# A change to a kernel

A Trainium2 kernel in raw Bass. Each change is traced through the code before it is run; then its result is given, and at the end why.

## The inputs

From the reference program:

~~~python
kernel_name = 'mk_adaln_ffn_d1_seqx_r4_6548fc'
_drawn_inputs = setup_inputs
def setup_inputs(seed: int=0):
    np.random.seed(seed)
    _w = jnp.asarray
    def _rec_inputs():
        import jax
        import jax.numpy as jnp
        _rk = jax.random.key(seed)
        x = -0.000125 + 0.9999 * jax.random.normal(jax.random.fold_in(_rk, 1), (2, 1024, 256), jnp.float32)
        _lenS = 1024 - jax.random.randint(jax.random.fold_in(_rk, 7), (2,), 0, max(1, 1024 // 4) + 1, jnp.int32)
        _lenS2 = 1024 - jax.random.randint(jax.random.fold_in(_rk, 8), (2,), 0, max(1, 1024 // 4) + 1, jnp.int32)
        cond_512 = 0.00782532 + 1.00527 * jax.random.normal(jax.random.fold_in(_rk, 11), (2, 128), jnp.float32)
        return (x, cond_512)
    x, cond_512 = _rec_inputs()
    def _L0_cond_setup():
        import jax, jax.numpy as jnp
        import numpy as np
        IN_DIM = 256
        OUT_DIM = 256
        MU_DIM = 128
        K = 30
        key = jax.random.key(seed)
        k1, k2, k3, k4, k5 = jax.random.split(key, 5)
        B, S = (16, 512)
        x = jax.random.normal(k1, (B, S, IN_DIM), dtype=jnp.float32)
        mu = jax.random.normal(k2, (B, MU_DIM), dtype=jnp.float32)
        W_dec = jax.random.normal(k3, (MU_DIM, (IN_DIM + 1) * K), dtype=jnp.float32) / np.sqrt(MU_DIM)
        b_dec = jax.random.normal(k4, ((IN_DIM + 1) * K,), dtype=jnp.float32) * 0.01
        V = jax.random.normal(k5, (K, OUT_DIM), dtype=jnp.float32) / np.sqrt(K)
        return {'x': x, 'mu': mu, 'W_dec': W_dec, 'b_dec': b_dec, 'V': V}
    _L0_cond_all = _L0_cond_setup()
    _L0_cond_in = {k: v for k, v in _L0_cond_all.items() if k in ('W_dec', 'b_dec', 'V')}
    del _L0_cond_all
    def _L0_ffn_setup():
        import jax, jax.numpy as jnp
        import numpy as np
        E = 8
        K = 2
        D = 256
        H = 256
        B, T = (2, 256)
        key = jax.random.key(seed)
        ks = jax.random.split(key, 6)
        s = 0.02
        return {'x': jax.random.normal(ks[0], (B, T, D), dtype=jnp.float32), 'gate_w': jax.random.normal(ks[1], (E, D), dtype=jnp.float32) * s, 'lb_bias': jnp.zeros((E,), dtype=jnp.float32), 'w1': jax.random.normal(ks[2], (E, H, D), dtype=jnp.float32) * s, 'w2': jax.random.normal(ks[3], (E, D, H), dtype=jnp.float32) * s, 'cfc': jax.random.normal(ks[4], (H, D), dtype=jnp.float32) * s, 'cproj': jax.random.normal(ks[5], (D, H), dtype=jnp.float32) * s}
    _L0_ffn_all = _L0_ffn_setup()
    _L0_ffn_in = {k: v for k, v in _L0_ffn_all.items() if k in ('gate_w', 'lb_bias', 'w1', 'w2', 'cfc', 'cproj')}
    del _L0_ffn_all
    return {'x': x, 'cond_512': cond_512, 'L0_cond_W_dec': _L0_cond_in['W_dec'], 'L0_cond_b_dec': _L0_cond_in['b_dec'], 'L0_cond_V': _L0_cond_in['V'], 'L0_ffn_gate_w': _L0_ffn_in['gate_w'], 'L0_ffn_lb_bias': _L0_ffn_in['lb_bias'], 'L0_ffn_w1': _L0_ffn_in['w1'], 'L0_ffn_w2': _L0_ffn_in['w2'], 'L0_ffn_cfc': _L0_ffn_in['cfc'], 'L0_ffn_cproj': _L0_ffn_in['cproj']}
def setup_inputs(seed=0):
    import zlib
    import numpy as np
    out = dict(_drawn_inputs(seed))
    spreads = {'L0_ffn_lb_bias': (0.0, 0.294)}
    factors = {'L0_cond_b_dec': 2.934}
    for name, (base, spread) in spreads.items():
        noise = np.random.default_rng([zlib.crc32(name.encode()), seed]).standard_normal(out[name].shape)
        drawn = base * np.exp(spread * noise) if base else spread * noise
        out[name] = jnp.asarray(drawn.astype(out[name].dtype))
    for name, factor in factors.items():
        out[name] = (out[name] * factor).astype(out[name].dtype)
    return out
~~~

## The kernel

This version passes the check below. Parts that the changes do not touch are left out, as marked.

~~~python
from contextlib import ExitStack
import concourse.bass as bass
from concourse import mybir
F32 = mybir.dt.float32
F32R = mybir.dt.float32r
F16 = mybir.dt.float16
I32 = mybir.dt.int32
ALU = mybir.AluOpType
ACT = mybir.ActivationFunctionType
X_AXIS = mybir.AxisListType.X
P = 128
BATCH, SEQ, D = 2, 1024, 256
N = BATCH * SEQ
E, H = 8, 256
MU, RANK = 128, 30
KD = D // P
CH = 512
NC = N // CH
CT = CH // P
G = 2
GN = N // G
GJ = GN // P
GC = NC // G
GT = (2 * GN + E * (P - 1)) // P
NT = G * GT
NQ = NT // 2
RING = 3
WCH = 6
WK = RANK // WCH
STAGE = 4
EW = KD * H + KD * D
BIG = 3.0e38
_WIDTHS = [("mu", BATCH), ("b_main", KD * RANK), ("gate", KD * E), ("lb", E), ("rank_score", E),
# ... lines 34 to 38 left out
PACK = _at
F16_TRI, F16_ONES, F16_IOTA, F16_TILE, F16_PACK = 0, P, 2 * P, 3 * P, 3 * P + GT + GT % 2
def build_moe(nc, small, small16, wdec, xT, xrows, experts, out):
    rows_dram = [nc.dram_tensor(f"cond_rows{g}", (GN, D), F32, kind="Internal").ap() for g in range(G)]
    y_dram = [nc.dram_tensor(f"expert_rows{g}", ((GT + 1) * P, D), F32, kind="Internal").ap() for g in range(G)]
# ... lines 44 to 46 left out
    with ExitStack() as ctx:
        def sb(name, shape, dt=F32):
            return ctx.enter_context(nc.sbuf_tensor(name, shape, dt))
        def sem(name):
            return ctx.enter_context(nc.semaphore(name))
# ... lines 52 to 82 left out
        slot = sb("slot", [P, 2, GJ])
# ... lines 84 to 101 left out
        at += RING * 2 * D
        y_sb = wreg[:, at:at + RING * 2 * D].rearrange("p (r t d) -> p r t d", r=RING, t=2)
        fin_xo = xo[:, :, :, :].rearrange("p c k n -> p (c k n)")
        fin_at = N // P * D
        fin_fit = (RANK * (D + 1) - fin_at) // (2 * D)
        def fin(g, j, c):
            if g == 0:
                return fin_xo[:, (2 * j + c) * D:(2 * j + c + 1) * D]
            if j < fin_fit:
                return wreg[:, fin_at + (2 * j + c) * D:fin_at + (2 * j + c + 1) * D]
            return orow[:, j - fin_fit, c, :]
        def col(name, rows=P):
            return pack[0:rows, COL[name][0]:COL[name][1]]
        tri = pack16[:, F16_TRI:F16_TRI + P]
        ones = pack16[:, F16_ONES:F16_ONES + P]
# ... lines 117 to 119 left out
        bank = [ctx.enter_context(nc.psum_tensor(f"bank{i}", [P, 512], F32)) for i in range(8)]
        route_ps = bank[0:2]
        pair_ps = bank[2:4]
        cond_ps = bank[4:8]
        x_ps, z_ps, ht_ps, y_ps = bank[4:8]
        out_ps = bank[6:8]
        small_loaded = sem("small_loaded")
# ... lines 127 to 131 left out
        gathered = [sem(f"gathered{r}") for r in range(RING)]
        y_written = [sem(f"y_written{r}") for r in range(RING)]
        edge_written = sem("edge_written")
        fin_loaded = [sem(f"fin_loaded{j}") for j in range(GJ)]
# ... lines 136 to 146 left out
        xt_done = sem("xt_done")
        z_done = sem("z_done")
        htr_done = sem("htr_done")
        yps_done = sem("yps_done")
        x_hi = sem("x_hi")
        gate_hi = sem("gate_hi")
# ... lines 153 to 160 left out
        ht_hi = sem("ht_hi")
        y_copied = sem("y_copied")
        sigmoid_done = sem("sigmoid_done")
        x_lo = sem("x_lo")
        gate_lo = sem("gate_lo")
        u_ready = sem("u_ready")
        cw_lo = sem("cw_lo")
        bias_ready = sem("bias_ready")
        o_ready = sem("o_ready")
        o_lo = sem("o_lo")
        route_step = sem("route_step")
        lg_ready = sem("lg_ready")
        mask_ready = sem("mask_ready")
        onehot_ready = sem("onehot_ready")
        token_ready = sem("token_ready")
        squared = sem("squared")
        sh_lo = sem("sh_lo")
        xs_lo = sem("xs_lo")
        ht_lo = sem("ht_lo")
        acc_ready = sem("acc_ready")
        half_ready = sem("half_ready")
        out_ready = sem("out_ready")
        x_lo_pool = sem("x_lo_pool")
        w_lo = sem("w_lo")
        DVE_X = 2
        GAP = 2
        LAST = NQ - 1
        LOOPS = (NQ - 2 - 3) // RING
        PEELED = range(2 + RING * LOOPS, NQ)
        BOUNDARY = (GT - 1) // 2
        assert GT % 2 == 1 and 0 < LOOPS and NT % 2 == 0 and GJ * 2 * 256 == NC * KD * CH
        block = ctx.enter_context(nc.Block())
        @block.sync
        def _(sp):
            sp.dma_start(pack[:, :], small).then_inc(small_loaded, 16)
            sp.dma_start(pack16[:, :], small16).then_inc(small_loaded, 16)
            width = WK * (D + 1)
            for i in range(WCH):
                if i == WCH - 1:
                    sp.dma_start(xo[:, 0, :, :], xT[0]).then_inc(x_loaded[0], 16)
                sp.dma_start(wreg[:, i * width:(i + 1) * width],
                             wdec[:, i * width:(i + 1) * width]).then_inc(wdec_loaded[i], 16)
            for c in range(1, NC):
                sp.dma_start(xo[:, c, :, :], xT[c]).then_inc(x_loaded[c], 16)
            sp.wait_ge(decoded, 1)
            for n in range(E + 1):
                if n >= STAGE:
                    sp.wait_ge(w_hi, n - STAGE + 1)
                    sp.wait_ge(w_lo, n - STAGE + 1)
                e = (n + E) % (E + 1)
                sp.dma_start(stage[:, n % STAGE, :], experts[e]).then_inc(stage_loaded[n % STAGE], 16)
            sp.wait_ge(w_hi, E + 1)
            sp.wait_ge(w_lo, E + 1)
            sp.dma_start(acc, xrows_v).then_inc(xrows_loaded, 16)
            def write_y(g, q, r, n, written=None):
                sp.wait_ge(y_copied, n)
                sp.dma_start(y_v[g][bass.ds(q - g * BOUNDARY, 1)].rearrange("a p t d -> p (a t) d"),
                             y_sb[:, r, :, :]).then_inc(y_written[r] if written is None else written, 16)
            def write_all(g, first, end):
                loops = (end - first) // RING
                with sp.Fori(0, loops) as i:
                    for u in range(RING):
                        write_y(g, RING * i + (first + u), (first + u) % RING, RING * i + (first + u + 1))
                for q in range(first + RING * loops, end):
                    write_y(g, q, q % RING, q + 1)
            write_all(0, 0, BOUNDARY)
            write_y(1, BOUNDARY, BOUNDARY % RING, BOUNDARY + 1, edge_written)
            sp.wait_ge(edge_written, 16)
            write_y(0, BOUNDARY, BOUNDARY % RING, BOUNDARY + 1)
            write_all(1, BOUNDARY + 1, NQ)
            for g in range(G):
                for j in range(GJ):
                    sp.wait_ge(out_ready, g * GJ + j + 1)
                    t0 = (g * GJ + j) * P
                    sp.dma_start(out[t0:t0 + P, :], fin(g, j, 1)).then_inc(out_written, 16)
            sp.wait_ge(out_written, 16 * G * GJ)
        @block.gpsimd
        def _(pool):
            for c in range(DVE_X, NC):
                pool.wait_ge(x_hi, c + 1)
                nc.gpsimd.tensor_tensor(xo_lo[:, c, :, :], xo[:, c, :, :], xo_hi[:, c, :, :].bitcast(F32),
                                        ALU.subtract).then_inc(x_lo_pool, 1)
            for n in range(E + 1):
                e = (n + E) % (E + 1)
                pool.wait_ge(w_hi, n + 1)
                nc.gpsimd.tensor_tensor(w_hl[:, e, 1, :], stage[:, n % STAGE, :], w_hl[:, e, 0, :].bitcast(F32),
                                        ALU.subtract).then_inc(w_lo, 1)
            def writes(r, pairs):
                return 16 * len(range(r, pairs, RING))
            def gather_y(g, j):
                for c in range(2):
                    nc.gpsimd.indirect_dma_start(
                        out=fin(g, j, c), out_offset=None, in_=y_dram[g],
                        in_offset=bass.IndirectOffsetOnAxis(ap=slot_i[:, g, c, j:j + 1], axis=0),
                    ).then_inc(fin_loaded[j], 16)
            pending = [(0, j) for j in range(GJ)]
            for q in range(NQ):
                for t in range(2):
                    s = 2 * q + t
                    g = s // GT
                    if s % GT == 0:
                        pool.wait_ge(token_ready, g + 1)
                        for r in range(2):
                            pool.wait_ge(rows_written[g][r], 16 * (GJ // 4))
                    if t == 0 and q >= RING:
                        pool.wait_ge(xt_done, q - RING + 1)
                    nc.gpsimd.indirect_dma_start(
                        out=xs[:, q % RING, t, :], out_offset=None, in_=rows_dram[g],
                        in_offset=bass.IndirectOffsetOnAxis(ap=token_of[:, s:s + 1], axis=0),
                    ).then_inc(gathered[q % RING], 16)
                if q >= BOUNDARY + 6 and pending:
                    if pending[0] == (0, 0):
                        for r in range(RING):
                            pool.wait_ge(y_written[r], writes(r, BOUNDARY + 1))
                        pool.wait_ge(token_done, G)
                        pool.wait_ge(rows_done, G * GJ // 2)
                        pool.wait_ge(o_lo, NC)
                    for _ in range(2):
                        if pending:
                            gather_y(*pending.pop(0))
            while pending:
                gather_y(*pending.pop(0))
            for r in range(RING):
                pool.wait_ge(y_written[r], writes(r, NQ))
            for j in range(GJ):
                gather_y(1, j)
        @block.tensor
        def _(pe):
            mm = nc.tensor.matmul
            def split_product(dst, terms):
                last = None
                for n, ((s_hi, s_lo), (m_hi, m_lo)) in enumerate(terms):
                    mm(dst, s_hi, m_hi, start=(n == 0), stop=False)
                    mm(dst, s_hi, m_lo, start=False, stop=False)
                    last = mm(dst, s_lo, m_hi, start=False, stop=(n == len(terms) - 1))
                return last
            pe.wait_ge(small_loaded, 32)
            u_ps = route_ps[0][:, 0:KD * RANK * BATCH].rearrange("p (h k b) -> p h k b", h=KD, b=BATCH)
# ... lines 299 to 358 left out
            def rows(g):
                for n in range(g * GJ // 2, (g + 1) * GJ // 2):
                    if n < 2:
                        pe.wait_ge(cw_lo, n + 1)
                    else:
                        pe.wait_ge(rows_copied, n - 1)
                    for t in range(2):
                        c, tt = (2 * n + t) // CT, (2 * n + t) % CT
                        for k in range(KD):
                            last = nc.tensor.transpose(pair_ps[n % 2][:, t * D + k * P:t * D + (k + 1) * P],
                                                       xo[:, c, k, tt * P:(tt + 1) * P], ident)
                    last.then_inc(rows_done, 1)
            def counts(g):
                pe.wait_ge(mask_ready, g + 1)
                cnt = route_ps[g][:, 0:GJ * E]
                flat = mask16[:, g, :, :].rearrange("p j e -> p (j e)")
                mm(cnt, tri, flat, start=True, stop=False)
                for j in range(GJ - 1):
                    later = GJ - 1 - j
                    mm(route_ps[g][:, (j + 1) * E:GJ * E].rearrange("p (j e) -> p j e", e=E), ones,
                       mask16[:, g, j:j + 1, :].to_broadcast([P, later, E]),
                       start=False, stop=(j == GJ - 2))
                mm(route_ps[g][:, GJ * E:(GJ + 1) * E], ones, msum16[:, g, :],
                   start=True, stop=True).then_inc(counts_done, 1)
            def tokens(g):
                for n in range(2 * GJ):
                    pe.wait_ge(onehot_ready, g * (2 * GJ + 1) + n + 2)
                    last = mm(route_ps[g][:, 0:GT], oh_lane[:, n, :], oh_token[:, n, :],
                              start=(n == 0), stop=(n == 2 * GJ - 1))
                last.then_inc(token_done, 1)
            def w_part(e, part, layer, k, m=None):
                lo = layer * KD * H + k * D
                return w_hl[:, e, part, lo:lo + D] if m is None else w_hl[:, e, part, lo + m * P:lo + (m + 1) * P]
            def shared_first(c):
                if c == 0:
                    pe.wait_ge(w_hi, 1)
                    pe.wait_ge(w_lo, 1)
                pe.wait_ge(o_lo, c + 1)
                for m in range(KD):
                    n = KD * c + m
                    if n < 2:
                        pe.wait_ge(rows_copied, G * GJ // 2)
                    else:
                        pe.wait_ge(squared, (n - 1) if n < KD * GAP + 2 else (n - 1) + NQ)
                    terms = [((w_part(E, 0, 0, k, m), w_part(E, 1, 0, k, m)),
                              (xo_hi[:, c, k, :], xo_lo[:, c, k, :])) for k in range(KD)]
                    split_product(pair_ps[n % 2][:, :], terms).then_inc(sh1_done, 1)
            def shared_second(c):
                pe.wait_ge(sh_hi, KD * (c + 1))
                pe.wait_ge(sh_lo, KD * (c + 1))
                for v in range(2):
                    n = 2 * c + v
                    if n < 2:
                        pe.wait_ge(o_ready, KD * NC)
                    elif n in (2 * GAP, 2 * GAP + 1):
                        pe.wait_ge(ht_lo, NQ)
                        pe.wait_ge(y_copied, NQ)
                    else:
                        pe.wait_ge(acc_ready, n - 1)
                    for t in range(2):
                        at_ = (2 * v + t) * P
                        terms = [((sh_hl[:, 0, k, at_:at_ + P], sh_hl[:, 1, k, at_:at_ + P]),
                                  (w_part(E, 0, 1, k), w_part(E, 1, 1, k))) for k in range(KD)]
                        last = split_product(out_ps[n % 2][:, t * D:(t + 1) * D], terms)
                    last.then_inc(sh2_done, 1)
# ... lines 424 to 432 left out
            shared_first(0)
            tokens(0)
            shared_second(0)
            counts(1)
            shared_first(1)
            tokens(1)
            shared_second(1)
            def expert_of(s):
                return pe.value_load(owner[0:1, bass.ds(s, 1)], min_val=0, max_val=E - 1)
            def dyn_w(e, part, layer, k):
                lo = layer * KD * H + k * D
                return w_hl[:, bass.ds(e, 1), part, lo:lo + D]
            def transpose_x(r, n_gathered):
                pe.wait_ge(gathered[r], 32 * n_gathered)
                for t in range(2):
                    for k in range(KD):
                        last = nc.tensor.transpose(x_ps[:, (t * KD + k) * P:(t * KD + k + 1) * P],
                                                   xs[:, r, t, k * P:(k + 1) * P], ident)
                last.then_inc(xt_done, 1)
            def first_layer(experts_, q):
                pe.wait_ge(xs_lo, q + 1)
                pe.wait_ge(squared, KD * GAP + q)
                for t in range(2):
                    terms = [((xs_hl[:, 0, t, k, :], xs_hl[:, 1, t, k, :]),
                              (dyn_w(experts_[t], 0, 0, k), dyn_w(experts_[t], 1, 0, k))) for k in range(KD)]
                    last = split_product(z_ps[:, t * H:(t + 1) * H], terms)
                last.then_inc(z_done, 1)
            def second_layer(experts_, q, y_free):
                pe.wait_ge(ht_lo, q + 1)
                if y_free is not None:
                    pe.wait_ge(y_copied, y_free)
                for t in range(2):
                    terms = [((ht_hl[:, 0, t, k, :], ht_hl[:, 1, t, k, :]),
                              (dyn_w(experts_[t], 0, 1, k), dyn_w(experts_[t], 1, 1, k))) for k in range(KD)]
                    last = split_product(y_ps[:, t * D:(t + 1) * D], terms)
                last.then_inc(yps_done, 1)
            def transpose_h(q):
                pe.wait_ge(squared, KD * GAP + q + 1)
                for t in range(2):
                    for k in range(KD):
                        last = nc.tensor.transpose(ht_ps[:, (t * KD + k) * P:(t * KD + k + 1) * P],
                                                   hid[:, t * H + k * P:t * H + (k + 1) * P], ident)
                last.then_inc(htr_done, 1)
            pe.wait_ge(w_lo, E + 1)
            pe.wait_ge(o_ready, KD * NC)
            pe.wait_ge(acc_ready, 2 * GAP)
            transpose_x(0, 1)
            for q in (0, 1):
                first_layer([expert_of(2 * q + t) for t in range(2)], q)
                transpose_x((q + 1) % RING, 1)
                if q == 1:
                    second_layer([expert_of(t) for t in range(2)], 0, None)
                transpose_h(q)
            with pe.Fori(0, LOOPS) as i:
                for u in range(RING):
                    q = RING * i + (2 + u)
                    now = [expert_of(2 * RING * i + (4 + 2 * u + t)) for t in range(2)]
                    before = [expert_of(2 * RING * i + (2 + 2 * u + t)) for t in range(2)]
                    first_layer(now, q)
                    transpose_x((u + 3) % RING, i + ((3 + u) // RING + 1))
                    second_layer(before, RING * i + (1 + u), RING * i + (1 + u))
                    transpose_h(q)
            for q in PEELED:
                first_layer([expert_of(2 * q + t) for t in range(2)], q)
                if q < LAST:
                    transpose_x((q + 1) % RING, (q + 1) // RING + 1)
                second_layer([expert_of(2 * q - 2 + t) for t in range(2)], q - 1, q - 1)
                transpose_h(q)
            second_layer([expert_of(2 * LAST + t) for t in range(2)], LAST, LAST)
            for c in range(GAP, NC):
                shared_first(c)
                shared_second(c)
        @block.scalar
        def _(act):
            copy = nc.scalar.activation
            def split_x(c):
                act.wait_ge(x_loaded[c], 16)
                copy(xo_hi[:, c, :, :], xo[:, c, :, :], ACT.Copy).then_inc(x_hi, 1)
            def split_w(n):
                e = (n + E) % (E + 1)
                act.wait_ge(stage_loaded[n % STAGE], 16 * (n // STAGE + 1))
                copy(w_hl[:, e, 0, :], stage[:, n % STAGE, :], ACT.Copy).then_inc(w_hi, 1)
            def split_o(c):
                act.wait_ge(o_ready, KD * (c + 1))
                copy(xo_hi[:, c, :, :], xo[:, c, :, :], ACT.Copy).then_inc(o_hi, 1)
            def copy_rows(n):
                g = 2 * n // GJ
                act.wait_ge(rows_done, n + 1)
                if n >= 2:
                    act.wait_ge(rows_written[2 * (n - 2) // GJ][n % 2], 16 * ((n - 2) % (GJ // 2) // 2 + 1))
                copy(orow[:, n % 2, :, :], pair_ps[n % 2][:, :].rearrange("p (t d) -> p t d", d=D),
                     ACT.Copy).then_inc(rows_copied, 1)
                act.wait_ge(rows_copied, n + 1)
                act.dma_start(rows_v[g][n % (GJ // 2)], orow[:, n % 2, :, :]).then_inc(rows_written[g][n % 2], 16)
            def relu_unit(ps, produced, n_produced, n_squared):
                act.wait_ge(produced, n_produced)
                if n_squared is not None:
                    act.wait_ge(squared, n_squared)
                copy(relu[:, :], ps[:, :], ACT.Relu).then_inc(relu_done, 1)
            def split_shared(c, m, n):
                act.wait_ge(squared, n + 1)
                if c >= 1:
                    act.wait_ge(sh2_done, 2 * c)
                copy(sh_hl[:, 0, m, :], hid[:, :], ACT.Copy).then_inc(sh_hi, 1)
            act.wait_ge(small_loaded, 32)
            copy(gate_hl[:, :, :, 0], col("gate").rearrange("p (k e) -> p k e", e=E), ACT.Copy).then_inc(gate_hi, 1)
            split_x(0)
            act.wait_ge(ut_done, 1)
            copy(ut_sb[:, :], route_ps[1][0:RANK, 0:BATCH * D], ACT.Copy).then_inc(ut_copied, 1)
            for b in range(BATCH):
                act.wait_ge(param_done, b + 2)
                copy(cw_hl[:, b, 0, :], pair_ps[b][:, :], ACT.Copy).then_inc(cw_hi, 1)
            for c in range(1, NC):
                split_x(c)
# ... lines 547 to 549 left out
                for _ in range(1):
                    split_w(w_n)
                    w_n += 1
            split_o(GC)
            for n in range(GJ // 2):
                copy_rows(n)
            for c in range(GC + 1, NC):
                split_w(w_n)
                w_n += 1
                split_o(c)
            for n in range(GJ // 2, GJ):
                copy_rows(n)
            act.wait_ge(lg_ready, 1)
            copy(gate_s[:, 0, :], lg[:, 0, :, :].rearrange("p j e -> p (j e)"), ACT.Sigmoid).then_inc(sigmoid_done, 1)
            for c in range(GAP):
                for m in range(KD):
                    n = KD * c + m
                    relu_unit(pair_ps[n % 2], sh1_done, n + 1, n if n else None)
                    split_shared(c, m, n)
                    if w_n <= E:
                        split_w(w_n)
                        w_n += 1
            while w_n <= E:
                split_w(w_n)
                w_n += 1
            act.wait_ge(lg_ready, 2)
            copy(gate_s[:, 1, :], lg[:, 1, :, :].rearrange("p j e -> p (j e)"), ACT.Sigmoid).then_inc(sigmoid_done, 1)
            def split_xs(q, n_first):
                act.wait_ge(xt_done, q + 1)
                if n_first is not None:
                    act.wait_ge(z_done, n_first)
                copy(xs_hl[:, 0, :, :, :].rearrange("p t k n -> p (t k n)"), x_ps[:, :], ACT.Copy).then_inc(xs_hi, 1)
            def split_ht(q, n_second):
                act.wait_ge(htr_done, q + 1)
                if n_second is not None:
                    act.wait_ge(yps_done, n_second)
                copy(ht_hl[:, 0, :, :, :].rearrange("p t k n -> p (t k n)"), ht_ps[:, :], ACT.Copy).then_inc(ht_hi, 1)
            def copy_y(q, r, n_written):
                act.wait_ge(yps_done, q + 1)
                if n_written is not None:
                    act.wait_ge(y_written[r], 16 * n_written)
                copy(y_sb[:, r, :, :].rearrange("p t d -> p (t d)"), y_ps[:, :], ACT.Copy).then_inc(y_copied, 1)
            UNITS = KD * GAP
            split_xs(0, None)
            for q in (0, 1):
                relu_unit(z_ps, z_done, q + 1, UNITS + q)
                split_xs(q + 1, q + 1)
                if q == 1:
                    copy_y(0, 0, None)
                split_ht(q, q if q else None)
            with act.Fori(0, LOOPS) as i:
                for u in range(RING):
                    q = RING * i + (2 + u)
                    relu_unit(z_ps, z_done, RING * i + (3 + u), RING * i + (UNITS + 2 + u))
                    split_xs(RING * i + (3 + u), RING * i + (3 + u))
                    copy_y(RING * i + (1 + u), (1 + u) % RING, i + (1 + u) // RING if u == 2 else i)
                    split_ht(q, RING * i + (2 + u))
            for q in PEELED:
                relu_unit(z_ps, z_done, q + 1, UNITS + q)
                if q < LAST:
                    split_xs(q + 1, q + 1)
                copy_y(q - 1, (q - 1) % RING, (q - 1) // RING)
                split_ht(q, q)
            copy_y(LAST, LAST % RING, LAST // RING)
            for c in range(GAP, NC):
                for m in range(KD):
                    n = KD * c + m
                    relu_unit(pair_ps[n % 2], sh1_done, n + 1, n + NQ)
                    split_shared(c, m, n + NQ)
        @block.vector
        def _(dve):
            tt, ts, stt, red = (nc.vector.tensor_tensor, nc.vector.tensor_scalar,
                                nc.vector.scalar_tensor_tensor, nc.vector.tensor_reduce)
            steps = [0]
            def step(ins):
                ins.then_inc(route_step, 1)
                steps[0] += 1
                dve.wait_ge(route_step, steps[0])
            def split_x(c):
                dve.wait_ge(x_hi, c + 1)
                tt(xo_lo[:, c, :, :], xo[:, c, :, :], xo_hi[:, c, :, :].bitcast(F32), ALU.subtract).then_inc(x_lo, 1)
            def add_bias(c):
                b = c * CH // SEQ
                for m in range(KD):
                    dve.wait_ge(cond_done, KD * c + KD)
                    ts(xo[:, c, m, :], cond_ps[(KD * c + m) % 4][:, :], bias[:, m, b:b + 1], None,
                       ALU.add).then_inc(o_ready, 1)
            def split_o(c):
                dve.wait_ge(o_hi, c + 1)
                tt(xo_lo[:, c, :, :], xo[:, c, :, :], xo_hi[:, c, :, :].bitcast(F32), ALU.subtract).then_inc(o_lo, 1)
            def choose(g):
                dve.wait_ge(logits_done, g + 1)
                red(lg[:, g, :, :], route_ps[g][:, 0:GJ * 2 * E].rearrange("p (j e s) -> p j e s", e=E, s=2),
                    X_AXIS, ALU.add).then_inc(lg_ready, 1)
                dve.wait_ge(lg_ready, g + 1)
                step(tt(biased[:, 0, :, :], lg[:, g, :, :],
                        col("lb").unsqueeze(1).to_broadcast([P, GJ, E]), ALU.add))
# ... lines 647 to 658 left out
                step(tt(mask16[:, g, :, :], sel[:, g, 0, :, :], sel[:, g, 1, :, :], ALU.add))
                with nc.allow_low_precision(reason="sums of at most 8 ones are exact in float16"):
                    red(msum16[:, g, :], mask16[:, g, :, :].rearrange("p j e -> p e j"), X_AXIS,
                        ALU.add).then_inc(mask_ready, 1)
            def place(g):
                dve.wait_ge(counts_done, g + 1)
                step(ts(ntile_i[:, :], route_ps[g][:, GJ * E:(GJ + 1) * E], 1.0 / P,
                        (P - 1) / P - (P - 1) / (2 * P), ALU.mult, ALU.add))
# ... lines 667 to 673 left out
                step(tt(picked[:, :, :, :].rearrange("p c j e -> p c (j e)"),
                        sel[:, g, :, :, :].rearrange("p c j e -> p c (j e)"),
                        slot_e[:, :, :].rearrange("p j e -> p (j e)").unsqueeze(1).to_broadcast([P, 2, GJ * E]),
                        ALU.mult))
                step(red(slot[:, :, :], picked[:, :, :, :], X_AXIS, ALU.add))
                step(ts(tile_i[:, :, :], slot[:, :, :], 1.0 / P, -(P - 1) / (2 * P), ALU.mult, ALU.add))
                step(nc.vector.tensor_copy(tile_f[:, :, :], tile_i[:, :, :]))
                step(stt(lane_f[:, :, :], tile_f[:, :, :], -float(P), slot[:, :, :], ALU.mult, ALU.add))
                if g:
                    dve.wait_ge(token_done, g)
                step(tt(oh_tile[:, :, :], iota_tile.unsqueeze(1).to_broadcast([P, 2 * GJ, GT]),
                        tile_f[:, :, :].rearrange("p c j -> p (c j)").unsqueeze(2).to_broadcast([P, 2 * GJ, GT]),
# ... lines 686 to 690 left out
                for n in range(2 * GJ):
                    ts(oh_lane[:, n, :], iota_lane, lane_f[:, n // GJ, n % GJ:n % GJ + 1], None,
                       ALU.is_equal).then_inc(onehot_ready, 1)
                step(tt(owner_cmp[:, :, :],
                        pack[0:1, COL["tile_no"][0]:COL["tile_no"][1]].unsqueeze(2).to_broadcast([1, GT, E]),
                        scan[0:1, 3, 4:].unsqueeze(1).to_broadcast([1, GT, E]), ALU.is_ge))
                step(red(owner_f[:, :], owner_cmp[:, :, :], X_AXIS, ALU.add))
                step(ts(owner[:, g * GT:(g + 1) * GT], owner_f[:, :], float(E - 1), None, ALU.min))
                step(ts(slot_i[:, g, :, :], slot[:, :, :], float(g * P), None, ALU.add))
                dve.wait_ge(token_done, g + 1)
                nc.vector.tensor_copy(token_of[:, g * GT:(g + 1) * GT], route_ps[g][:, 0:GT]).then_inc(token_ready, 1)
            def weights(g):
                dve.wait_ge(sigmoid_done, g + 1)
                step(tt(picked[:, :, :, :].rearrange("p c j e -> p c (j e)"),
                        sel[:, g, :, :, :].rearrange("p c j e -> p c (j e)"),
                        gate_s[:, g, :].unsqueeze(1).to_broadcast([P, 2, GJ * E]), ALU.mult))
                step(red(wgt[:, g, :, :], picked[:, :, :, :], X_AXIS, ALU.add))
                step(tt(wsum[:, :], wgt[:, g, 0, :], wgt[:, g, 1, :], ALU.add))
                step(ts(wsum[:, :], wsum[:, :], 1e-6, None, ALU.add))
                step(nc.vector.reciprocal(wsum[:, :], wsum[:, :]))
                step(tt(wgt[:, g, :, :], wgt[:, g, :, :], wsum[:, :].unsqueeze(1).to_broadcast([P, 2, GJ]), ALU.mult))
            def square(ps, n, n_free, free):
                dve.wait_ge(relu_done, n + 1)
                if free is not None:
                    dve.wait_ge(free, n_free)
                stt(hid[:, :], ps[:, :], 0.0, relu[:, :], ALU.max, ALU.mult).then_inc(squared, 1)
            def shared_unit(c, m, n, n_free, free):
                square(pair_ps[(KD * c + m) % 2], n, n_free, free)
                dve.wait_ge(sh_hi, KD * c + m + 1)
                tt(sh_hl[:, 1, m, :], hid[:, :], sh_hl[:, 0, m, :].bitcast(F32), ALU.subtract).then_inc(sh_lo, 1)
            def add_shared(n):
                dve.wait_ge(xrows_loaded, 16)
                dve.wait_ge(sh2_done, n + 1)
                tt(acc[:, 2 * n:2 * n + 2, :], out_ps[n % 2][:, :].rearrange("p (t d) -> p t d", d=D),
                   acc[:, 2 * n:2 * n + 2, :], ALU.add).then_inc(acc_ready, 1)
            dve.wait_ge(small_loaded, 32)
            dve.wait_ge(gate_hi, 1)
            tt(gate_hl[:, :, :, 1], col("gate").rearrange("p (k e) -> p k e", e=E),
               gate_hl[:, :, :, 0].bitcast(F32), ALU.subtract).then_inc(gate_lo, 1)
            step(nc.vector.memset(scan[:, :, :], 0.0))
            split_x(0)
            dve.wait_ge(decoded, 1)
            tt(u_sb[:, :, :, :].rearrange("p b h k -> p b (h k)"),
               route_ps[0][:, 0:KD * RANK * BATCH].rearrange("p (hk b) -> p b hk", b=BATCH),
               col("b_main").unsqueeze(1).to_broadcast([P, BATCH, KD * RANK]), ALU.add).then_inc(u_ready, 1)
            ts(u_last[:, :], route_ps[1][0:RANK, 0:BATCH], col("b_last", RANK), None, ALU.add).then_inc(u_ready, 1)
            dve.wait_ge(param_done, 1)
            nc.vector.tensor_copy(bias[:, :, :], cond_ps[0][:, 0:KD * BATCH].rearrange("p (m b) -> p m b", b=BATCH))\
                .then_inc(bias_ready, 1)
            for b in range(BATCH):
                dve.wait_ge(cw_hi, b + 1)
                tt(cw_hl[:, b, 1, :], pair_ps[b][:, :], cw_hl[:, b, 0, :].bitcast(F32), ALU.subtract)\
                    .then_inc(cw_lo, 1)
            for c in range(1, DVE_X):
                split_x(c)
            dve.wait_ge(bias_ready, 1)
            for c in range(GC + 1):
                add_bias(c)
                split_o(c)
            choose(0)
            for c in range(GC + 1, NC):
                add_bias(c)
                split_o(c)
            place(0)
            weights(0)
            choose(1)
            UNITS = KD * GAP
            for c in range(GAP):
                for m in range(KD):
                    n = KD * c + m
                    shared_unit(c, m, n, n, sh_lo if n else None)
            place(1)
            weights(1)
            for n in range(2 * GAP):
                add_shared(n)
            def split_xs(q):
                dve.wait_ge(xs_hi, q)
                tt(xs_hl[:, 1, :, :, :].rearrange("p t k n -> p (t k n)"), x_ps[:, :],
                   xs_hl[:, 0, :, :, :].rearrange("p t k n -> p (t k n)").bitcast(F32), ALU.subtract)\
                    .then_inc(xs_lo, 1)
            def split_ht(q):
                dve.wait_ge(ht_hi, q)
                tt(ht_hl[:, 1, :, :, :].rearrange("p t k n -> p (t k n)"), ht_ps[:, :],
                   ht_hl[:, 0, :, :, :].rearrange("p t k n -> p (t k n)").bitcast(F32), ALU.subtract)\
                    .then_inc(ht_lo, 1)
            split_xs(1)
            for q in (0, 1):
                square(z_ps, UNITS + q, q if q else UNITS, htr_done if q else sh_lo)
                split_xs(q + 2)
                split_ht(q + 1)
            with dve.Fori(0, LOOPS) as i:
                for u in range(RING):
                    square(z_ps, RING * i + (UNITS + 2 + u), RING * i + (2 + u), htr_done)
                    split_xs(RING * i + (4 + u))
                    split_ht(RING * i + (3 + u))
            for q in PEELED:
                square(z_ps, UNITS + q, q, htr_done)
                if q < LAST:
                    split_xs(q + 2)
                split_ht(q + 1)
            def combine(g, j):
                dve.wait_ge(fin_loaded[j], 32 * (g + 1))
                stt(fin(g, j, 0), fin(g, j, 0), wgt[:, g, 0, j:j + 1], acc[:, g * GJ + j, :],
                    ALU.mult, ALU.add).then_inc(half_ready, 1)
                dve.wait_ge(half_ready, g * GJ + j + 1)
                stt(fin(g, j, 1), fin(g, j, 1), wgt[:, g, 1, j:j + 1], fin(g, j, 0),
                    ALU.mult, ALU.add).then_inc(out_ready, 1)
            done = 0
            for c in range(GAP, NC):
                for m in range(KD):
                    n = KD * c + m
                    shared_unit(c, m, n + NQ, NQ if n == UNITS else n, htr_done if n == UNITS else sh_lo)
                    for _ in range(GJ // (KD * (NC - GAP))):
                        combine(0, done)
                        done += 1
                add_shared(2 * c)
                add_shared(2 * c + 1)
            for j in range(GJ):
                if j % 2 == 0:
                    dve.wait_ge(acc_ready, GJ // 2 + j // 2 + 1)
                combine(1, j)
def kernel(x, cond_512, L0_cond_W_dec, L0_cond_b_dec, L0_cond_V, L0_ffn_gate_w, L0_ffn_lb_bias,
           L0_ffn_w1, L0_ffn_w2, L0_ffn_cfc, L0_ffn_cproj):
    import numpy as np
    import concourse.bacc as bacc
    from concourse.bass_utils import run_bass_kernel_spmd
    def arr(a):
        return np.asarray(a)
    rows = arr(x).reshape(N, D)
    x_t = np.ascontiguousarray(rows.T.reshape(KD, P, NC, CH).transpose(2, 1, 0, 3))
# ... lines 821 to 823 left out
    def put(name, a):
        small[0:a.shape[0], COL[name][0]:COL[name][1]] = a
# ... lines 826 to 829 left out
    put("lb", np.tile(arr(L0_ffn_lb_bias), (P, 1)))
    put("V", arr(L0_cond_V))
    put("rank_score", np.tile(np.arange(E, 0, -1, dtype=np.float32), (P, 1)))
    put("token", (np.arange(GJ)[None, :] * P + np.arange(P)[:, None]).astype(np.float32))
    put("tile_no", np.tile(np.arange(GT, dtype=np.float32), (P, 1)))
    put("ident", np.eye(P, dtype=np.float32))
# ... lines 836 to 840 left out
    def halves(w):
        return w.T.reshape(KD, P, -1).transpose(1, 0, 2).reshape(P, -1)
    first = [arr(L0_ffn_w1)[e] for e in range(E)] + [arr(L0_ffn_cfc)]
    second = [arr(L0_ffn_w2)[e] for e in range(E)] + [arr(L0_ffn_cproj)]
# ... lines 845 to 848 left out
    args = [nc.dram_tensor(k, a.shape, mybir.dt.from_np(a.dtype), kind="ExternalInput").ap()
            for k, a in arrays.items()]
    out = nc.dram_tensor("out_dram", (N, D), F32, kind="ExternalOutput").ap()
    build_moe(nc, *args, out)
    r = run_bass_kernel_spmd(nc, [arrays], core_ids=[0])
    return r.results[0]["out_dram"].reshape(BATCH, SEQ, D)
~~~

## The check

Each version is built for the chip and then run in the instruction-level simulator with its race detector on. The run must end, and the outputs must be finite and agree with the reference within bounds. A version can fail by a data race, a semaphore race, a deadlock, NaN or inf, wrong values, a read of memory that it has not written, or a refusal by the build. The simulator fills memory that was never written with NaN and refuses most reads of bytes that still belong to an earlier tile.

## Change 1, to the kernel above

~~~diff
--- before.py
+++ after.py
@@ -185,8 +185,9 @@
         DVE_X = 2
         GAP = 2
         LAST = NQ - 1
-        LOOPS = (NQ - 2 - 3) // RING
-        PEELED = range(2 + RING * LOOPS, NQ)
+        HEAD = 2 + RING
+        LOOPS = (NQ - HEAD - 1) // RING
+        TAIL = range(HEAD + RING * LOOPS, NQ)
         BOUNDARY = (GT - 1) // 2
         assert GT % 2 == 1 and 0 < LOOPS and NT % 2 == 0 and GJ * 2 * 256 == NC * KD * CH
         block = ctx.enter_context(nc.Block())
@@ -492,7 +493,7 @@
                     transpose_x((u + 3) % RING, i + ((3 + u) // RING + 1))
                     second_layer(before, RING * i + (1 + u), RING * i + (1 + u))
                     transpose_h(q)
-            for q in PEELED:
+            for q in TAIL:
                 first_layer([expert_of(2 * q + t) for t in range(2)], q)
                 if q < LAST:
                     transpose_x((q + 1) % RING, (q + 1) // RING + 1)
@@ -604,7 +605,7 @@
                     split_xs(RING * i + (3 + u), RING * i + (3 + u))
                     copy_y(RING * i + (1 + u), (1 + u) % RING, i + (1 + u) // RING if u == 2 else i)
                     split_ht(q, RING * i + (2 + u))
-            for q in PEELED:
+            for q in TAIL:
                 relu_unit(z_ps, z_done, q + 1, UNITS + q)
                 if q < LAST:
                     split_xs(q + 1, q + 1)
@@ -783,7 +784,7 @@
                     square(z_ps, RING * i + (UNITS + 2 + u), RING * i + (2 + u), htr_done)
                     split_xs(RING * i + (4 + u))
                     split_ht(RING * i + (3 + u))
-            for q in PEELED:
+            for q in TAIL:
                 square(z_ps, UNITS + q, q, htr_done)
                 if q < LAST:
                     split_xs(q + 2)
~~~

### Trace

1. The diff, hunk by hunk.
   - Constants: `LOOPS` becomes `(NQ - HEAD - 1) // RING` with `HEAD = 2 + RING`, and `PEELED` becomes `TAIL = range(HEAD + RING * LOOPS, NQ)`.
   - `pe`: the last loop over `first_layer`, `transpose_x`, `second_layer` and `transpose_h` runs over `TAIL`. It touches `xs_lo`, `squared`, `xt_done`, `z_done`, `yps_done` and `htr_done`.
   - `act`: the last loop over `relu_unit`, `split_xs`, `copy_y` and `split_ht` runs over `TAIL`. It touches `relu_done`, `xs_hi`, `y_copied` and `ht_hi`.
   - `dve`: the last loop over `square`, `split_xs` and `split_ht` runs over `TAIL`. It touches `squared`, `xs_lo` and `ht_lo`.
   - No buffer, bank or shape changes.

2. Numbers. GN = 1024 and GJ = 8. GT = (2048 + 8·127) // 128 = 3064 // 128 = 23, so NT = 46, NQ = 23 and BOUNDARY = 11. Before: LOOPS = 18 // 3 = 6 and PEELED = 20, 21, 22. After: HEAD = 5, LOOPS = (23 − 5 − 1) // 3 = 5 and TAIL = range(5 + 15, 23) = 20, 21, 22. The assert `0 < LOOPS` holds with 5.

3. Do the printed loops start at HEAD? All three heads are still `for q in (0, 1)`, and the body still uses `q = RING * i + (2 + u)`. With i = 0 this gives q = 2, 3, 4; with i = 2 it gives 8, 9, 10; with i = 4, the last trip, it gives 14, 15, 16. The tail begins at 20. Pairs 17, 18 and 19 are handled by none of `pe`, `act` and `dve`. The question is whether the run carries on with missing pairs or stops.

4. Counts at the end of the dynamic loops.
   - `xt_done`: 1 from `transpose_x(0, 1)`, 2 from the head, 15 from the loop, so 18. The last call, u = 2 and i = 4, waits `gathered[2]` for 32·6, which is pair 17 (2, 5, 8, 11, 14, 17), and Pool does gather that pair.
   - `z_done`: 2 + 15 = 17.
   - `relu_done`: 4 shared units + 2 + 15 = 21.
   - `xs_lo`: `split_xs(1)`, then 2, then 15, so 18.
   - `y_copied`: 1 from the head and 15 from the loop, so 16.
   - Each wait inside the loops has the value that the passing version used for the same q, so trips up to q = 16 complete.

5. First tail trip, q = 20, engine by engine.
   - `pe`: `first_layer` starts with `pe.wait_ge(xs_lo, q + 1)`, so 21 is needed where the count is 18.
   - `dve`: `square(z_ps, UNITS + q, ...)` waits `relu_done` for 4 + 20 + 1 = 25, where the count is 21.
   - `act`: `relu_unit(z_ps, z_done, q + 1, UNITS + q)` waits `z_done` for 21, where the count is 17.

6. Can any other increment release one of these? `xs_lo` is raised only by `dve`'s `split_xs`, which comes after the blocked `square`. `relu_done` is raised only by `act`'s `relu_unit`, the instruction behind the blocked wait. `z_done` is raised only by `pe`'s `first_layer`, behind the `xs_lo` wait. So `pe` needs `dve`, `dve` needs `act` and `act` needs `pe`, each below its count by 3 or 4. The engines have their own instruction streams and meet only through semaphores, as the Trainium skill's Architecture page states, so nothing skips the waits.

7. The remaining queues. `pool` at q = 20 waits `xt_done` for 18 and passes; at q = 21 it needs 19 and stops. Its early combine gathers at q = 17 wait `y_written[r]` for `writes(r, 12)` = 64. Sync writes pairs 0 to 15 while `y_copied` reaches 16, so those are met. Sync then waits for `y_copied` 17 at pair 16 and stops. Neither queue raises a semaphore that step 5 needs.

8. Could a race come earlier? Up to q = 16 the instructions and waits are those of the passing kernel. The early `gather_y` calls write `fin` slots behind `token_done`, `rows_done` and `o_lo`, with values unchanged by the diff. Pool's reuse of `xs` slots waits `xt_done` at the same values; for q = 20 it is pair 17's transpose that frees slot 2, and that one did run. No new access is unordered. Every printed use of `PEELED` was renamed, so no undefined name appears there.

9. Weighing. The single fault is the gap of pairs 17 to 19. It leads to a three-way cycle at q = 20 that holds on every schedule and comes before any output row is written, so wrong values cannot be reached. The forecast is that the run will not end.

Verdict before the run: it deadlocks (chance of passing: 2 in 100).

### Result

The version deadlocked.

~~~text
DeadlockException: Deadlock detected!
simulate(): machine quiescent with 5 timeline(s) still parked — deadlock:
  Core 0: ACT waits for PE, PE waits for DVE, DVE waits for ACT.
  The program has branches, so an instruction said to be still to come may never run.
  Core 0: ACT is stuck at I-2690 (EventSemaphore, just before kernel.py:532): z_done (Sem147) is 17 and must be >= 21. PE I-1886 (Matmult, kernel.py:296) would add 1, but comes 20 instructions after I-1826, where PE is stuck; 2 more instructions would add to it.
  Core 0: PE is stuck at I-1826 (EventSemaphore, just before kernel.py:294): xs_lo (Sem177) is 18 and must be >= 21. DVE I-3086 (TensorTensor, kernel.py:769) would add 1, but comes 2 instructions after I-3083, where DVE is stuck; 1 more instruction would add to it.
  Core 0: DVE is stuck at I-3083 (EventSemaphore, just before kernel.py:717): relu_done (Sem157) is 21 and must be >= 25. ACT I-2691 (Activation, kernel.py:532) would add 1, but comes 1 instruction after I-2690, where ACT is stuck; 6 more instructions would add to it.
  Core 0: SP is stuck at I-3223 (FusedRegOps, just before kernel.py:218): y_copied (Sem161) is 16 and must be >= 17. ACT I-2697 (Activation, kernel.py:592) would add 1, but comes 5 instructions after I-2690, where ACT is stuck; 3 more instructions would add to it.
  Core 0: PL is stuck at I-435 (RegisterMove, just before kernel.py:268): xt_done (Sem146) is 18 and must be >= 19. PE I-1891 (Matmult, kernel.py:450) would add 1, but comes 24 instructions after I-1826, where PE is stuck; 1 more instruction would add to it.
~~~

## Trying a fix

Step 3 found the gap, pairs 17 to 19, and step 5 its cycle: `z_done` 17 of 21 on ACT, `xs_lo` 18 of 21 on PE, `relu_done` 21 of 25 on DVE. All three heads must reach `HEAD`, with the dynamic loops continuing there.

~~~diff
--- before.py
+++ after.py
@@ -479,11 +479,11 @@
             pe.wait_ge(acc_ready, 2 * GAP)
             transpose_x(0, 1)
-            for q in (0, 1):
+            for q in range(HEAD):
                 first_layer([expert_of(2 * q + t) for t in range(2)], q)
-                transpose_x((q + 1) % RING, 1)
-                if q == 1:
-                    second_layer([expert_of(t) for t in range(2)], 0, None)
+                transpose_x((q + 1) % RING, (q + 1) // RING + 1)
+                if q >= 1:
+                    second_layer([expert_of(2 * q - 2 + t) for t in range(2)], q - 1, (q - 1) or None)
                 transpose_h(q)
-            with pe.Fori(0, LOOPS) as i:
+            with pe.Fori(1, LOOPS + 1) as i:
                 for u in range(RING):
                     q = RING * i + (2 + u)
@@ -593,11 +593,11 @@
             UNITS = KD * GAP
             split_xs(0, None)
-            for q in (0, 1):
+            for q in range(HEAD):
                 relu_unit(z_ps, z_done, q + 1, UNITS + q)
                 split_xs(q + 1, q + 1)
-                if q == 1:
-                    copy_y(0, 0, None)
+                if q >= 1:
+                    copy_y(q - 1, (q - 1) % RING, (q - 1) // RING or None)
                 split_ht(q, q if q else None)
-            with act.Fori(0, LOOPS) as i:
+            with act.Fori(1, LOOPS + 1) as i:
                 for u in range(RING):
                     q = RING * i + (2 + u)
@@ -776,9 +776,9 @@
                     .then_inc(ht_lo, 1)
             split_xs(1)
-            for q in (0, 1):
+            for q in range(HEAD):
                 square(z_ps, UNITS + q, q if q else UNITS, htr_done if q else sh_lo)
                 split_xs(q + 2)
                 split_ht(q + 1)
-            with dve.Fori(0, LOOPS) as i:
+            with dve.Fori(1, LOOPS + 1) as i:
                 for u in range(RING):
                     square(z_ps, RING * i + (UNITS + 2 + u), RING * i + (2 + u), htr_done)
~~~

Heads cover 0 to 4, dynamic trips i = 1 to 5 cover 5 to 19, and `TAIL` covers 20 to 22. Each pair keeps the passing version's order and wait counts; the head's gather and y-slot counts now follow q. The new risks are a loop starting at 1 and more statically emitted `value_load` calls on `pe`. Both look small, so a pass is likely. Chance of passing: 90 in 100.

The patched version passed the check.

The run confirms that heads, dynamic loops and `TAIL` now join on PE, ACT and DVE, and that a loop starting at 1 builds and runs; the patched version was not run on a chip. It cures the fault, builds the five-pair head that `HEAD` names and keeps `LOOPS` = 5. No order is added: only `y_written` waits for 0 drop out of ACT's head. The run tested the hunks together, so none is proven alone.

## Why change 1 failed

The rule is arithmetic in the code: on PE, ACT and DVE, head, loop body and tail must together run every pair once and in order. Before the change a head of two pairs and six trips of three ended exactly where `PEELED` began.

The waits are semaphore waits on independent instruction streams, and the Trainium skill's page on debugging hangs lists unsatisfiable waits as a cause, so a chip would likely hang too (not run).

The trace in hindsight. The forecast was right. Step 3 decided it by finding the gap between the loops and the tail; step 5 gave the three blocked waits. The counts in steps 4, 5 and 7 match the message. Step 3's "handled by none" is too strong: the bodies for pairs 17 to 19 are missing, but pair 17 is transposed and split in the trip for 16, as step 4's counts of 18 show. The result bears out step 6, that nothing else releases the cycle. On step 8's question, no earlier race was reported, and the patched version passed with the race detector on.

To carry over. When a change moves the end of a peeled head, the trip count or the start of a peeled tail, list the indices run by head, loop body and tail on every engine, and check that they join without a gap or an overlap, since a constant such as `HEAD` moves no head or loop body until those loops use it.
